# A change to a kernel

A Trainium2 kernel in raw Bass. Each change is traced through the code before it is run; then its result is given, and at the end why.

## The inputs

The reference program's inputs, by name, type and shape:

~~~text
x: float32 [16, 256, 256]
ctx_1024: float32 [16, 120, 256]
mask_BxSxS2_ik1: int32 [16, 256, 120]
L0_xattn_Wq: float32 [256, 256]
L0_xattn_Wkv: float32 [256, 512]
L0_ffn_W1: float32 [8, 256, 1024]
L0_ffn_b1: float32 [8, 1024]
L0_ffn_W2: float32 [8, 1024, 256]
L0_ffn_b2: float32 [8, 256]
L0_ffn_gate_W: float32 [256, 8]
L0_ffn_shared_W: float32 [256, 256]
L0_ffn_shared_b: float32 [256]
L0_ffn_gamma: float32 [256]
L0_ffn_beta: float32 [256]
L1_xattn_Wq: float32 [256, 256]
L1_xattn_Wk: float32 [256, 256]
L1_xattn_Wv: float32 [256, 256]
L1_ffn_weight: float32 [256, 256]
L1_ffn_bias: float32 [256]
~~~

## The kernel

This version passes the check below. Parts that the changes do not touch are left out, as marked.

~~~python
from contextlib import ExitStack
import numpy as np
import concourse.bass as bass
from concourse import mybir
from concourse.bass import IndirectOffsetOnAxis
F32 = mybir.dt.float32
BF16 = mybir.dt.bfloat16
I32 = mybir.dt.int32
U32 = mybir.dt.uint32
ALU = mybir.AluOpType
ACT = mybir.ActivationFunctionType
AX = mybir.AxisListType
P = 128
B, S, D = 16, 256, 256
TOK = B * S
TILES = TOK // P
KC = D // P
CTX = 120
# ... lines 19 to 21 left out
E, HID = 8, 1024
# ... lines 23 to 37 left out
def ge(eng, sem, value):
    if isinstance(value, int) and value <= 0:
        return
    eng.wait_ge(sem, value)
def ge_alone(eng, sem, value, met):
    if isinstance(value, int):
        ge(eng, sem, value)
        return
    eng.lower_val(value)
    eng.wait_ge(*met)
    eng.wait_ge(sem, value)
# ... lines 49 to 51 left out
        if debug is not None and name in debug:
# ... lines 53 to 60 left out
        def sb(name, shape, dt=F32, stack=outer):
            return stack.enter_context(nc.sbuf_tensor(name, shape, dt))
        def sem(name):
            return outer.enter_context(nc.semaphore(name))
# ... lines 65 to 89 left out
def attention_phase(nc, sem, ident, eps_c, shared, logits, w1_sb, s_w1, x, ctx, wq0, wkv0,
                    w1, gate_w, shared_w, shared_b, x2_d, xn2_d):
    st = ExitStack()
    with st:
        def sb(name, shape, dt=F32):
            return st.enter_context(nc.sbuf_tensor(name, shape, dt))
        def ps(name, shape, dt=F32):
            return st.enter_context(nc.psum_tensor(name, shape, dt))
# ... lines 98 to 106 left out
        xnT = sb("a_xnT", [P, KC, S])
# ... lines 108 to 115 left out
        pT = [sb(f"a_probsT{h}", [P, 4, P]) for h in range(2)]
# ... lines 117 to 135 left out
        v_ps = S_ps[0][0:CTX, 0, 0:D]
        k_ps = S_ps[0][:, 0, 0:KC * CTX].rearrange("p (k n) -> p k n", k=KC)
        ctxT_ps = S_ps[0][:, 1, 0:KC * CTX].rearrange("p (k n) -> p k n", k=KC)
# ... lines 139 to 161 left out
        s_v = sem("a_v_ready")
# ... lines 163 to 195 left out
        def exists(n, limit=TILES):
            return not isinstance(n, int) or 0 <= n < limit
        with nc.Block() as block:
            @block.sync
            def _(sp):
# ... lines 201 to 247 left out
                for u in range(2):
                    sp.wait_ge(s_x2st[u], 16 * B)
                    sp.wait_ge(s_xn2st[u], 16 * B)
            @block.gpsimd
            def _(pool):
# ... lines 253 to 273 left out
                def ln1(b):
# ... lines 275 to 283 left out
                    pool.tensor_scalar(a, a, 1.5, None, ALU.add).then_inc(s_nt1, 1)
                    pool.wait_ge(s_nt1, 4 * b + 3)
                    pool.tensor_tensor(a, a, y1[:], ALU.mult).then_inc(s_nt1, 1)
                def ln2(t):
# ... lines 288 to 296 left out
                    pool.tensor_scalar(a, a, 1.5, None, ALU.add).then_inc(s_nt2, 1)
# ... lines 298 to 309 left out
                def body(b):
                    if exists(b + 1, B):
                        ln1(b + 1)
                    if exists(2 * b - 1):
                        ln2(2 * b - 1)
                    if exists(b + 1, B):
                        key_blocks(b + 1)
                    ln2(2 * b)
# ... lines 318 to 320 left out
            def _(pe):
# ... lines 322 to 356 left out
                def scores(u, h):
                    for r in range(2):
                        rows = slice(64 * r, 64 * r + 64)
                        i = pe.matmul(S_ps[h][:, r, 0:4 * CTX], qT[rows, h, u * P:(u + 1) * P],
                                      kbd[rows, h].rearrange("p j c -> p (j c)"),
                                      start=True, stop=True)
                    i.then_inc(s_S, 1)
# ... lines 364 to 370 left out
                def weigh(t, q):
                    pe.wait_ge(s_T, 4 * t + q + 1)
                    for j in range(4):
                        i = pe.matmul(O_ps[VB * j:VB * (j + 1), q * P:(q + 1) * P],
                                      vaug[0:CTX, 4 * q + j, :], pT[q % 2][0:CTX, j, :],
                                      start=True, stop=True, skip_group_check=True)
                    i.then_inc(s_pv, 1)
# ... lines 378 to 402 left out
                def body(b):
                    for u in range(2):
# ... lines 405 to 408 left out
                        else:
                            pe.wait_ge(s_v, b + 1)
# ... lines 411 to 427 left out
                        if u == 0:
                            pe.wait_ge(s_v, b + 1)
# ... lines 430 to 450 left out
            def _(dve):
# ... lines 452 to 473 left out
                def less_max(t, h):
# ... lines 475 to 481 left out
                    dve.tensor_tensor(
                        pr[h][:].rearrange("p (r j) c -> p r j c", r=2), sc,
                        mx[h][:].rearrange("p (r j) -> p r j", r=2).unsqueeze(3)
                        .broadcast_to([P, 2, 4, CTX]), ALU.subtract).then_inc(s_sub, 1)
                def combine(t, u):
# ... lines 487 to 497 left out
                    dve.tensor_tensor(x2[u][:], x2[u][:], xres[u][:], ALU.add).then_inc(s_x2, 1)
                    dve.wait_ge(s_x2, t + 1)
                    dve.bn_stats(bn2[:], x2[u][:]).then_inc(s_bn2, 1)
                    ge_alone(dve, s_bn2, t + 1, (s_sbb, 16))
                    dve.bn_aggr(mv2[:], bn2[:]).then_inc(s_st2, 1)
# ... lines 503 to 534 left out
            def _(act):
# ... lines 536 to 539 left out
                def guess1(b):
                    act.wait_ge(s_st1, b + 1)
                    act.activation(y1[:], mv1[:, :, 1], ACT.Ln, bias=eps_c[:]).then_inc(s_ln1, 1)
                    act.wait_ge(s_ln1, b + 1)
                    act.activation(y1[:], y1[:], ACT.Exp, scale=-0.5).then_inc(s_y1, 1)
                def guess2(t):
                    act.wait_ge(s_st2, t + 1)
                    act.activation(y2[:], mv2[:, 1:2], ACT.Ln, bias=eps_c[:]).then_inc(s_ln2, 1)
                    act.wait_ge(s_ln2, t + 1)
                    act.activation(y2[:], y2[:], ACT.Exp, scale=-0.5).then_inc(s_y2, 1)
                def keep_inputs(b):
                    act.wait_ge(s_xnT_p, b + 1)
                    act.copy(xnT[:], xnT_ps).then_inc(s_xnT, 1)
                    act.wait_ge(s_ctxT_p, b + 1)
                    act.copy(ctxT[:], ctxT_ps).then_inc(s_ctxT, 1)
                def keep_projected(b):
                    act.wait_ge(s_k_p, b + 1)
                    ge(act, s_kbd, b)
                    act.copy(kT[:], k_ps).then_inc(s_k, 1)
                    act.wait_ge(s_q_p, b + 1)
                    act.copy(qT[:], q_ps).then_inc(s_q, 1)
                def keep_values(b):
                    act.wait_ge(s_v_p, b + 1)
                    ge(act, s_pv, 8 * b)
                    act.copy(vaug[0:CTX, :, 0:DH], v_ps.rearrange("p (h v) -> p h v", v=DH)
                             ).then_inc(s_v, 1)
                def exponents(t, h):
                    act.wait_ge(s_sub, 2 * t + h + 1)
                    act.activation(pr[h][:], pr[h][:], ACT.Exp, scale=DH ** -0.5
                                   ).then_inc(s_exp, 1)
# ... lines 570 to 574 left out
                def keep_oT(t):
                    act.wait_ge(s_pv, 4 * t + 4)
                    ge(act, s_ob, t)
                    act.copy(oT[:].rearrange("p q n -> p (q n)"), O_ps[:, :]).then_inc(s_oT, 1)
# ... lines 579 to 618 left out
def routing_phase(nc, sem, w2_sb, w2, s_w2, shared, logits, weights12, gather_idx,
                  scatter_idx, tile_expert, sh_d):
    st = ExitStack()
    with st:
        def sb(name, shape, dt=F32):
            return st.enter_context(nc.sbuf_tensor(name, shape, dt))
        def ps(name, shape, dt=F32):
            return st.enter_context(nc.psum_tensor(name, shape, dt))
# ... lines 627 to 650 left out
        nt = [sb(f"r_ntiles{i}", [P, E]) for i in range(5)]
# ... lines 652 to 669 left out
        s_g = sem("r_shared_gelu")
# ... lines 671 to 678 left out
        s_v = sem("r_onehots_used")
        s_val = sem("r_values_psum")
        with nc.Block() as block:
# ... lines 682 to 701 left out
            def _(dve):
# ... lines 703 to 739 left out
                src = 0
                n = 1
                while n < TILES:
# ... lines 743 to 745 left out
                    src = 1 - src
# ... lines 747 to 753 left out
                while n < E:
                    c = nt[k]
                    dve.tensor_copy(c[:, 0:n], src_n[:, 0:n])
                    done(dve.tensor_tensor(c[:, n:], src_n[:, n:], src_n[:, 0:E - n], ALU.add))
                    src_n, n, k = c, 2 * n, k + 1
                last_tile = src_n
                start = nt[4]
                done(dve.tensor_tensor(start[:], last_tile[:], nt[0][:], ALU.subtract))
                done(dve.tensor_scalar(start[:], start[:], float(P), None, ALU.mult))
                done(dve.tensor_tensor(pos[:], total[:], c_all, ALU.subtract))
                done(dve.tensor_tensor(pos[:], pos[:], W_ps[:].rearrange("p (t e) -> p t e", e=E),
                                       ALU.add))
                done(dve.tensor_tensor(pos[:], pos[:], start[:].unsqueeze(1)
                                       .broadcast_to([P, TILES, E]), ALU.add))
                for k in range(2):
                    done(dve.tensor_tensor(tmp[:], pos[:], oh[k][:], ALU.mult))
                    done(dve.tensor_reduce(posk[:, :, k], tmp[:], AX.X, ALU.add))
# ... lines 771 to 776 left out
                with dve.Fori(0, TILES) as t:
                    for k in range(2):
                        dve.wait_ge(s_v, 2 * t + k + 1)
# ... lines 780 to 787 left out
                done(dve.tensor_tensor(ends[:], last_tile[:].unsqueeze(1).broadcast_to([P, NS, E]),
                                       iota_f[:, 0:NS].unsqueeze(2).broadcast_to([P, NS, E]),
                                       ALU.is_le))
                done(dve.tensor_reduce(te[:], ends[:], AX.X, ALU.add))
# ... lines 792 to 794 left out
                done(dve.scalar_tensor_tensor(out=val[:], in0=V_ps[:, 1, :], scalar=float(2 * P),
                                              in1=val2[:], op0=ALU.mult, op1=ALU.add))
                done(dve.tensor_scalar(val_i[:], val[:], -1.0, 0.0, ALU.add, ALU.max))
# ... lines 798 to 800 left out
                done(dve.tensor_tensor(val2[:], val2[:], val[:], ALU.add))
                done(dve.tensor_scalar(scatter_idx[:, 0:NS], val2[:], -1.0, None, ALU.add))
            @block.scalar
            def _(act):
# ... lines 805 to 809 left out
                for n in range(2):
                    act.activation(shared[:, n * half:(n + 1) * half],
                                   shared[:, n * half:(n + 1) * half], ACT.Gelu).then_inc(s_g, 1)
            @block.tensor
            def _(pe):
# ... lines 815 to 818 left out
                pe.sem_inc(s_v, 2)
# ... lines 820 to 823 left out
                add_values(0, start=True, stop=False).then_inc(s_v, 1)
                pe.wait_ge(s_lo, 2)
                add_values(1, start=False, stop=False).then_inc(s_v, 1)
                with pe.Fori(1, TILES - 1) as t:
                    for k in range(2):
                        pe.wait_ge(s_lo, 2 * t + k + 1)
                        add_values(k, start=False, stop=False).then_inc(s_v, 1)
                pe.wait_ge(s_lo, 2 * TILES - 1)
                add_values(0, start=False, stop=False).then_inc(s_v, 1)
# ... lines 833 to 835 left out
            def _(sp):
                half = TILES // 2
                for n in range(2):
                    sp.wait_ge(s_g, n + 1)
# ... lines 840 to 844 left out
def expert_phase(nc, sem, ident, w1_sb, w2_sb, b1_bc, b2_bc, s_w1, s_w2, s_b12, b1, b2,
                 gather_idx, scatter_idx, tile_expert, xn2_d, y_d):
    st = ExitStack()
    with st:
        def sb(name, shape, dt=F32):
            return st.enter_context(nc.sbuf_tensor(name, shape, dt))
        def ps(name, shape, dt=F32):
            return st.enter_context(nc.psum_tensor(name, shape, dt))
# ... lines 853 to 861 left out
        H_ps = ps("b_H", [P, HID])
        hT_ps = ps("b_hT", [P, HID])
        x_ps = ps("b_xT", [P, D])
        y_ps = ps("b_Y", [P, D])
# ... lines 866 to 877 left out
        s_y = sem("b_y_ready")
# ... lines 879 to 887 left out
        with nc.Block() as block:
# ... lines 889 to 895 left out
            def _(pool):
                def gather(n, i):
                    ge_alone(pool, s_xT_p, n - 1, (s_b12, 32))
                    ge(pool, s_x[i], 8 * (n - i))
                    pool.tensor_copy(gi[i][:], gather_idx[:, bass.ds(n, 1)]).then_inc(s_gi, 1)
                    ge_alone(pool, s_gi, n + 1, (s_b12, 32))
                    pool.indirect_dma_start(xg[i][:], None, xn2_d, IndirectOffsetOnAxis(gi[i][:], 0)
                                            ).then_inc(s_x[i], 16)
                def scatter(n, i):
                    ge_alone(pool, s_y_st[i], 8 * (n - i), (s_b12, 32))
                    pool.tensor_copy(si[i][:], scatter_idx[:, bass.ds(n, 1)]).then_inc(s_si, 1)
                    ge_alone(pool, s_si, n + 1, (s_b12, 32))
                    ge(pool, s_y, n + 1)
# ... lines 909 to 913 left out
                def body(n, i, first, last):
                    if not (isinstance(n, int) and n >= NS - 2):
                        gather(n + 2, i)
                    if not first:
                        scatter(n - 1, 1 - i)
                    if last:
                        scatter(n, i)
# ... lines 921 to 924 left out
            def _(pe):
                def turn_rows(n, i):
                    pe.wait_ge(s_x[i], 8 * (n - i) + 16)
                    ge(pe, s_xT, n)
                    for k in range(KC):
                        j = pe.transpose(x_ps[:, k * P:(k + 1) * P], xg[i][:, k * P:(k + 1) * P],
                                         ident[:])
                    j.then_inc(s_xT_p, 1)
# ... lines 933 to 947 left out
                def second_product(n, e):
                    ge(pe, s_y, n)
# ... lines 950 to 958 left out
                turn_rows(0, 0)
# ... lines 960 to 963 left out
                turn_rows(1, 1)
                def body(n, i, first, last):
# ... lines 966 to 972 left out
                    if not last:
                        first_product(n + 1, 1, e)
                        if not (isinstance(n, int) and n == NS - 2):
                            turn_rows(n + 2, i)
# ... lines 977 to 979 left out
            def _(dve):
                def bias_hidden(n, h, e):
                    dve.wait_ge(s_h_p, 2 * n + h + 1)
                    ge(dve, s_hT_p, 2 * n - 1 + h)
                    dve.tensor_tensor(hid[:, h * HH:(h + 1) * HH], H_ps[:, h * HH:(h + 1) * HH],
                                      b1_bc[:, bass.ds(e * HID + h * HH, HH)], ALU.add
# ... lines 986 to 991 left out
                def finish(n, i, e):
                    dve.wait_ge(s_y_p, n + 1)
                    ge(dve, s_y_st[i], 8 * (n - i))
                    dve.tensor_tensor(y[i][:], y_ps[:], b2_bc[:, bass.ds(e * D, D)], ALU.add
                                      ).then_inc(s_y, 1)
# ... lines 997 to 1003 left out
                def body(n, i, first, last):
                    keep_hiddenT(n, 0)
                    keep_hiddenT(n, 1)
                    if not last:
                        e = expert_of(n + 1)
                        bias_hidden(n + 1, 0, e)
                        bias_hidden(n + 1, 1, e)
                    finish(n, i, expert_of(n))
                tiles(dve, body)
            @block.scalar
            def _(act):
# ... lines 1015 to 1018 left out
                def keep_rowsT(n):
                    act.wait_ge(s_xT_p, n + 1)
                    ge(act, s_h_p, 2 * n)
                    act.copy(xT[:], x_ps[:]).then_inc(s_xT, 1)
# ... lines 1023 to 1026 left out
                def body(n, i, first, last):
                    if not last:
                        gelu(n + 1, 0)
                        gelu(n + 1, 1)
                        if not (isinstance(n, int) and n == NS - 2):
                            keep_rowsT(n + 2)
                tiles(act, body)
def second_phase(nc, sem, ident, eps_c, weights12, x2_d, sh_d, y_d, ctx, mask, gamma, beta,
                 wq1, wk1, wv1, ffn_w, ffn_b, out):
    st = ExitStack()
    with st:
        def sb(name, shape, dt=F32):
            return st.enter_context(nc.sbuf_tensor(name, shape, dt))
        def ps(name, shape, dt=F32):
            return st.enter_context(nc.psum_tensor(name, shape, dt))
        T2 = [P, 2, D]
# ... lines 1043 to 1048 left out
        fw = sb("c_fw", T2)
        fwd = sb("c_fwd", T2)
# ... lines 1051 to 1053 left out
        fb = sb("c_fb", [P, D])
        yk = [sb(f"c_yk{i}", [P, 2, 2, D]) for i in range(2)]
        sh = [sb(f"c_sh{i}", T2) for i in range(2)]
        x2 = [sb(f"c_x2_{i}", T2) for i in range(2)]
        w12 = [sb(f"c_w12_{i}", [P, 2, 2]) for i in range(2)]
        acc = sb("c_acc", T2)
        nrm = sb("c_nrm", T2)
        x3 = [sb(f"c_x3_{i}", T2) for i in range(2)]
# ... lines 1062 to 1069 stand in the diff
        bias = sb("c_bias", [P, 2, CTX])
        z = sb("c_z", [P, 2, CTX])
        nmax = sb("c_nmax", [P, 2])
        pr = sb("c_probs", [P, 2, CTX])
        psum_ = sb("c_prob_sum", [P, 2])
        rs = sb("c_rs", [P, 2])
        pT = sb("c_probsT", [P, 2, P])
        x4 = [sb(f"c_x4_{i}", T2) for i in range(2)]
        xn4 = sb("c_xn4", T2)
# ... lines 1079 to 1081 left out
        vq = sb("c_vq", T2)
        ex = sb("c_exp", T2)
        mg = sb("c_magic", T2)
        sq = sb("c_shifted", T2)
# ... lines 1086 to 1107 stand in the diff
        pT_ps = zp_ps[0:CTX, 256:512].rearrange("p (u n) -> p u n", u=2)
        o_ps = ps("c_o_ps", T2)
        xdT_ps = ps("c_xdT_ps", [P, 2, KC, P])
        f_ps = ps("c_f_ps", T2)
        s_w = sem("c_attention_weights")
        s_fw = sem("c_ffn_weight")
        s_vec = sem("c_vectors")
# ... lines 1115 to 1128 left out
        s_ctxT_p = sem("c_ctxT_psum")
        s_ctxT = sem("c_ctxT_ready")
        s_g_p = sem("c_g_psum")
        s_g = sem("c_g_ready")
        s_v_p = sem("c_v_psum")
        s_v = sem("c_v_ready")
# ... lines 1135 to 1140 left out
        s_z_p = sem("c_z_psum")
        s_z1 = sem("c_z_kept")
        s_z2 = sem("c_z_masked")
        s_mx = sem("c_max_ready")
        s_e = sem("c_probs_ready")
        s_pT_p = sem("c_probsT_psum")
        s_pT = sem("c_probsT_ready")
# ... lines 1148 to 1153 stand in the diff
        s_vq = sem("c_vq_ready")
        s_ex = sem("c_exponents")
        s_mg = sem("c_magic_ready")
        s_sq = sem("c_shifted_ready")
# ... lines 1158 to 1161 left out
        s_f_p = sem("c_ffn_psum")
        s_x4b = sem("c_x4_bias")
        s_o = sem("c_out_ready")
# ... lines 1165 to 1176 stand in the diff
        def block_maxima(dve, src, n):
            dve.tensor_reduce(am[:], src.rearrange("p u (g c) -> p (u g) c", c=BLK), AX.X,
                              ALU.max, apply_absolute_value=True).then_inc(s_am, 1)
        def scales(dve, n):
            dve.wait_ge(s_am, n + 1)
            ge(dve, s_xd, n)
            dve.tensor_scalar(sc[:], am[:], 1.0 / QMAX, TINY, ALU.mult, ALU.max
                              ).then_inc(s_sc, 1)
        def reciprocal_scales(dve, n):
            dve.wait_ge(s_sc, n + 1)
            dve.reciprocal(rsc[:], sc[:]).then_inc(s_rsc, 1)
        def blocks(a):
            return a[:].rearrange("p u (g c) -> p (u g) c", c=BLK)
        def per_block(a):
            return a[:].unsqueeze(2).broadcast_to([P, 2 * NB, BLK])
        def to_blocks(pool, src, n):
            pool.wait_ge(s_rsc, n + 1)
            ge(pool, s_sq, n)
            pool.tensor_tensor(blocks(vq), src, per_block(rsc), ALU.mult).then_inc(s_vq, 1)
        def exponents(dve, n):
            dve.wait_ge(s_vq, n + 1)
            dve.tensor_scalar(ex[:].bitcast(U32), vq[:].bitcast(U32), 0x7F800000, None,
                              ALU.bitwise_and).then_inc(s_ex, 1)
        def magic(dve, n):
            dve.wait_ge(s_ex, n + 1)
            dve.tensor_scalar(mg[:], ex[:], 1.0, ROUND3, ALU.max, ALU.mult).then_inc(s_mg, 1)
        def shift(dve, n):
            dve.wait_ge(s_mg, n + 1)
            dve.scalar_tensor_tensor(out=sq[:], in0=vq[:], scalar=TIE, in1=mg[:], op0=ALU.add,
                                     op1=ALU.add).then_inc(s_sq, 1)
        def shift_back(dve, n):
            dve.wait_ge(s_sq, n + 1)
            dve.tensor_tensor(rq[:], sq[:], mg[:], ALU.subtract).then_inc(s_rq, 1)
        def scale_back(dve, dst, n):
# ... lines 1211 to 1234 stand in the diff
            pool.tensor_scalar(c, g["mv"][:, :, 1], EPS, -0.5, ALU.add, ALU.mult
                               ).then_inc(g["s_nt"], 1)
            pool.wait_ge(g["s_nt"], 5 * n + 1)
            pool.tensor_tensor(a, a, c, ALU.mult).then_inc(g["s_nt"], 1)
            ge_alone(pool, g["s_nt"], 5 * n + 2, (s_vec, 48))
            pool.tensor_scalar(a, a, 1.5, None, ALU.add).then_inc(g["s_nt"], 1)
            pool.wait_ge(g["s_nt"], 5 * n + 3)
# ... lines 1242 to 1253 stand in the diff
                def rows(a, b):
                    return a[bass.ds(b * S, S), :].rearrange("(u p) d -> p u d", p=P)
                def load(n, i):
# ... lines 1257 to 1261 left out
                    sp.dma_start(sh[i][:], rows(sh_d, n)).then_inc(s_sh[i], 16)
                    ge(sp, s_x3, n - 1)
                    sp.dma_start(x2[i][:], rows(x2_d, n)).then_inc(s_x2[i], 16)
                def load_attention(n, i):
                    ge(sp, s_ctxT_p, n - 1)
                    sp.dma_start(ctx_t[i][0:CTX, :], ctx[bass.ds(n, 1)]
# ... lines 1268 to 1273 left out
                for dst, src in ((gam, gamma), (bet, beta), (fb, ffn_b)):
                    sp.dma_start(dst[:], src.partition_broadcast(P)).then_inc(s_vec, 16)
                load_attention(0, 0)
                for dst, src in ((wk, wk1), (wq, wq1), (wv, wv1)):
                    sp.dma_start(dst[:], src.rearrange("(k p) n -> p k n", p=P)).then_inc(s_w, 16)
                def body(n, i):
# ... lines 1280 to 1288 stand in the diff
            def _(pool):
                def keep_weights(n, i):
                    ge(pool, s_a2, n - 1)
                    pool.tensor_copy(w12[i][:], weights12[:, bass.ds(2 * n, 2), :]
                                     ).then_inc(s_w12, 1)
                def add_beta(n, i):
                    pool.wait_ge(s_x2[i], 8 * (n - i) + 16)
                    if isinstance(n, int) and n == 0:
                        pool.wait_ge(s_vec, 48)
                    pool.tensor_tensor(x2[i][:], x2[i][:],
# ... lines 1299 to 1305 stand in the diff
                    ge_alone(pool, s_keep, n + 1, (s_vec, 48))
                    pool.tensor_scalar(bias[:], keep[:], -MASKED, MASKED, ALU.mult, ALU.add
# ... lines 1308 to 1336 stand in the diff
                def add_second(n, i):
                    dve.wait_ge(s_a1, n + 1)
                    for u in range(2):
                        a = dve.scalar_tensor_tensor(out=acc[:, u, :], in0=yk[i][:, u, 1, :],
                                                     scalar=w12[i][:, u, 1:2], in1=acc[:, u, :],
                                                     op0=ALU.mult, op1=ALU.add)
                    a.then_inc(s_a2, 1)
                def add_shared(n, i):
                    dve.wait_ge(s_a2, n + 1)
                    dve.wait_ge(s_sh[i], 8 * (n - i) + 16)
                    dve.scalar_tensor_tensor(out=acc[:], in0=sh[i][:], scalar=0.5, in1=acc[:],
                                             op0=ALU.mult, op1=ALU.add).then_inc(s_acc, 1)
# ... lines 1349 to 1355 stand in the diff
                    ge(dve, s_mb, n)
                    dve.tensor_scalar(keep[:], mk[i][:], 0.0, None, ALU.not_equal
                                      ).then_inc(s_keep, 1)
                def scaled(n):
                    dve.wait_ge(s_z_p, n + 1)
                    ge(dve, s_e, n)
                    dve.scalar_tensor_tensor(out=z[:], in0=z_ps, scalar=float(D) ** -0.5,
                                             in1=keep[:], op0=ALU.mult, op1=ALU.mult
                                             ).then_inc(s_z1, 1)
                def masked(n):
                    dve.wait_ge(s_z1, n + 1)
                    dve.wait_ge(s_mb, n + 1)
                    dve.tensor_tensor(z[:], z[:], bias[:], ALU.add).then_inc(s_z2, 1)
# ... lines 1369 to 1371 left out
                def probs_sums(n):
                    dve.wait_ge(s_e, n + 1)
                    dve.reciprocal(rs[:], psum_[:]).then_inc(s_rs, 1)
                def attended(n, i):
# ... lines 1376 to 1392 stand in the diff
                reciprocal_scales(dve, 0)
                exponents(dve, 0)
                magic(dve, 0)
                shift(dve, 0)
# ... lines 1397 to 1458 stand in the diff
                def keep_xnT(n):
                    act.wait_ge(s_xnT_p, n + 1)
                    ge(act, s_z_p, n)
                    act.copy(xnT[:], xnT_ps[:]).then_inc(s_xnT, 1)
                def keep_context(n):
# ... lines 1464 to 1476 stand in the diff
                    ge(act, s_rs, n)
                    for u in range(2):
                        a = act.activation(pr[:, u, :], z[:, u, :], ACT.Exp, bias=nmax[:, u:u + 1],
                                           accum_out=psum_[:, u:u + 1])
                    a.then_inc(s_e, 1)
                def keep_probsT(n):
                    act.wait_ge(s_pT_p, n + 1)
                    ge(act, s_o_p, n)
                    act.copy(pT[0:CTX], pT_ps).then_inc(s_pT, 1)
                def keep_xdT(n):
                    act.wait_ge(s_xdT_p, n + 2)
                    ge(act, s_f_p, n)
                    act.copy(xdT[:], xdT_ps[:]).then_inc(s_xdT, 1)
                load_exp_and_log(nc, act)
                act.wait_ge(s_wT_p, 1)
                act.copy(wkT[:], xnT_ps[:]).then_inc(s_wT, 1)
                act.wait_ge(s_wT_p, 2)
                act.copy(wqT[:], w_ps[:]).then_inc(s_wT, 1)
# ... lines 1495 to 1532 stand in the diff
                def turn_quantised(src, n):
                    pe.wait_ge(s_xd, n + 1)
                    if isinstance(n, int) and n == 1:
                        pe.wait_ge(s_wdT, 1)
                    elif not isinstance(n, int) or n > 1:
                        pe.wait_ge(s_xdT, n - 1)
                    for u in range(2):
                        for k in range(KC):
                            j = pe.transpose(xdT_ps[:, u, k, :], src[:, u, k * P:(k + 1) * P],
                                             ident[:])
                    j.then_inc(s_xdT_p, 1)
                def linear(n):
                    pe.wait_ge(s_xdT, n + 1)
                    ge(pe, s_o, n)
                    for u in range(2):
                        for k in range(KC):
                            j = pe.matmul(f_ps[:, u, :], xdT[:, u, k, :], wdT[:, k, :],
                                          start=(k == 0), stop=(k == KC - 1))
                    j.then_inc(s_f_p, 1)
                def turn_weights(dst, src):
                    for m in range(KC):
                        for k in range(KC):
                            j = pe.transpose(dst[:, m, k * P:(k + 1) * P],
                                             src[:, k, m * P:(m + 1) * P], ident[:])
                    j.then_inc(s_wT_p, 1)
                def weights_product():
                    pe.wait_ge(s_wT, 2)
                    for k in range(KC):
                        for m in range(KC):
                            j = pe.matmul(o_ps[:, k, :], wkT[:, m, k * P:(k + 1) * P],
                                          wqT[:, m, :], start=(m == 0), stop=(m == KC - 1))
                    j.then_inc(s_kq_p, 1)
                def turn_context(n, i):
                    pe.wait_ge(s_ctx[i], 8 * (n - i) + 16)
                    ge(pe, s_ctxT, n)
                    for k in range(KC):
                        j = pe.transpose(ctxT_ps[:, k, :], ctx_t[i][0:CTX, k * P:(k + 1) * P],
# ... lines 1570 to 1576 stand in the diff
                            j = pe.transpose(xnT_ps[:, k, u * P:(u + 1) * P],
                                             xn3[:, u, k * P:(k + 1) * P], ident[:])
                    j.then_inc(s_xnT_p, 1)
                def project(n):
# ... lines 1581 to 1583 left out
                    ge(pe, s_g, n)
                    for m in range(KC):
                        for k in range(KC):
                            j = pe.matmul(g_ps[:, m, :], wkq[:, k, m * P:(m + 1) * P],
                                          ctxT[:, k, :], start=(k == 0), stop=(k == KC - 1))
                    j.then_inc(s_g_p, 1)
                    ge(pe, s_v, n)
                    for k in range(KC):
# ... lines 1592 to 1604 stand in the diff
                    pe.wait_ge(s_e, n + 1)
                    ge(pe, s_pT, n)
# ... lines 1607 to 1618 stand in the diff
                turn_weights(xnT_ps, wk)
# ... lines 1620 to 1641 stand in the diff
        "L0_ffn_shared_b", "L0_ffn_gamma", "L0_ffn_beta", "L1_xattn_Wq", "L1_xattn_Wk",
        "L1_xattn_Wv", "L1_ffn_weight", "L1_ffn_bias"]
def kernel(**inputs):
# ... lines 1645 to 1656 left out
    return r.results[0]["result"].reshape(B, S, D)
~~~

## The check

Each version is built for the chip and then run in the instruction-level simulator with its race detector on. The run must end, and the outputs must be finite and agree with the reference within bounds. A version can fail by a data race, a semaphore race, a deadlock, NaN or inf, wrong values, a read of memory that it has not written, or a refusal by the build. The simulator fills memory that was never written with NaN and refuses most reads of bytes that still belong to an earlier tile. The race detector takes semaphore waits and drains, with what follows from them, as order. Queue order serves between TensorE's matmuls and transposes, except in the row-tile case below; on another engine it does not order a compute instruction's write after an earlier compute instruction's read, whatever the distance. It also counts as data races, when nothing orders them, two engines on one PSUM bank and 32-partition quadrant, reads included; two matmuls from different row tiles of one tiling mode into one bank and quadrant; and two Pool instructions in which different Q7 cores both read or both write the same 16 partitions, the cores being counted from each operand's start partition. A wait on an engine's compute instruction covers its earlier compute instructions. Most reads of SBUF or PSUM bytes last written under another tensor's name are refused, padding included.

## Change 1, to the kernel above

~~~diff
--- before.py
+++ after.py
@@ -1062,8 +1062,8 @@
         xn3 = sb("c_xn3", T2)
         ctx_t = [sb(f"c_ctx{i}", [P, D]) for i in range(2)]
         ctxT = sb("c_ctxT", [P, KC, CTX])
-        gT = sb("c_gT", [P, KC, CTX])
-        vv = sb("c_v", [P, D])
+        gT = [sb(f"c_gT{i}", [P, KC, CTX]) for i in range(2)]
+        vv = [sb(f"c_v{i}", [P, D]) for i in range(2)]
         xnT = sb("c_xnT", [P, KC, S])
         mk = [sb(f"c_mask{i}", [P, 2, CTX], I32) for i in range(2)]
         keep = sb("c_keep", [P, 2, CTX])
@@ -1086,22 +1086,23 @@
         rq = sb("c_rounded", T2)
         xd = sb("c_xd", T2)
         xdT = sb("c_xdT", [P, 2, KC, P])
-        x4b = sb("c_x4b", T2)
+        x4b = [sb(f"c_x4b{i}", T2) for i in range(2)]
         o = sb("c_out", T2)
         ln = {}
-        for n in ("l", "m", "q"):
-            ln[n] = dict(bn=sb(f"c_{n}bn", [P, 2, 6]), mv=sb(f"c_{n}mv", [P, 2, 2]),
-                         y=sb(f"c_{n}y", [P, 2]), nt=sb(f"c_{n}nt", [P, 2, 2]),
-                         nb=sb(f"c_{n}nb", [P, 2]),
-                         s_st=sem(f"c_{n}_stats"),
-                         s_y=sem(f"c_{n}_guess"), s_nt=sem(f"c_{n}_newton"),
-                         s_n=sem(f"c_{n}_normalised"))
-        L, M, Q = ln["l"], ln["m"], ln["q"]
+        for n, cols in (("l", 2), ("r", 4)):
+            ln[n] = dict(bn=sb(f"c_{n}bn", [P, cols, 6]), mv=sb(f"c_{n}mv", [P, cols, 2]),
+                         y=sb(f"c_{n}y", [P, cols]), nt=sb(f"c_{n}nt", [P, cols, 2]),
+                         nb=sb(f"c_{n}nb", [P, cols]),
+                         s_y=sem(f"c_{n}_guess"), s_nt=sem(f"c_{n}_newton"))
+        L, R = ln["l"], ln["r"]
+        s_st = {g: sem(f"c_{g}_stats") for g in ("l", "x3", "x4")}
+        s_n = {g: sem(f"c_{g}_normalised") for g in ("l", "x3", "x4")}
         xnT_ps = ps("c_xnT_ps", [P, KC, S])
         w_ps = ps("c_w_ps", [P, KC, D])
-        kv_ps = ps("c_kv_ps", [P, 512])
-        ctxT_ps = kv_ps[:, 0:KC * CTX].rearrange("p (k c) -> p k c", k=KC)
-        v_ps = kv_ps[0:CTX, D:2 * D]
+        ctxT_ps = w_ps[:].rearrange("p k d -> p (k d)")[:, 0:KC * CTX
+                                                        ].rearrange("p (k c) -> p k c", k=KC)
+        v_bank = ps("c_v_ps", [P, 512])
+        v_ps = v_bank[0:CTX, 0:D]
         g_ps = ps("c_g_ps", [P, KC, CTX])
         zp_ps = ps("c_zp_ps", [P, 512])
         z_ps = zp_ps[:, 0:2 * CTX].rearrange("p (u c) -> p u c", u=2)
@@ -1148,6 +1149,7 @@
         s_o_p = sem("c_attn_psum")
         s_rs = sem("c_rs_ready")
         s_x4 = sem("c_x4_ready")
+        s_mv = sem("c_norms_cleared")
         s_am = sem("c_amax_ready")
         s_sc = sem("c_scale_ready")
         s_rsc = sem("c_rscale_ready")
@@ -1165,12 +1167,12 @@
         s_ost = sem("c_out_stored")
         s_wdT = sem("c_wdT_ready")
         def batches(eng, body):
-            for n in range(4):
+            for n in range(5):
                 body(n, n % 2)
             with eng.Fori(0, (B - 6) // 2) as g:
-                body(2 * g + 4, 0)
                 body(2 * g + 5, 1)
-            for n in range(B - 2, B + 3):
+                body(2 * g + 6, 0)
+            for n in range(B - 1, B + 4):
                 body(n, n % 2)
         def exists(n):
             return not isinstance(n, int) or 0 <= n < B
@@ -1211,24 +1213,22 @@
             dve.wait_ge(s_rq, n + 1)
             ge(dve, s_xdT_p, n)
             dve.tensor_tensor(blocks(dst), blocks(rq), per_block(sc), ALU.mult).then_inc(s_xd, 1)
-        def stats(dve, g, src, n):
+        def stats(dve, g, col, of, src):
             for u in range(2):
-                i = dve.bn_stats(g["bn"][:, u, :], src[:, u, :])
-            i.then_inc(g["s_st"], 1)
-        def mean_var(dve, g, n):
-            ge_alone(dve, g["s_st"], 2 * n + 1, (s_vec, 48))
+                i = dve.bn_stats(g["bn"][:, col + u, :], src[:, u, :])
+            i.then_inc(s_st[of], 1)
+        def mean_var(dve, g, col, of, n):
+            ge_alone(dve, s_st[of], 2 * n + 1, (s_vec, 48))
             for u in range(2):
-                i = dve.bn_aggr(g["mv"][:, u, :], g["bn"][:, u, :])
-            i.then_inc(g["s_st"], 1)
+                i = dve.bn_aggr(g["mv"][:, col + u, :], g["bn"][:, col + u, :])
+            i.then_inc(s_st[of], 1)
         def guess(act, g, n):
-            act.wait_ge(g["s_st"], 2 * n + 2)
             act.activation(g["y"][:], g["mv"][:, :, 1], ACT.Ln, bias=eps_c[:]
                            ).then_inc(g["s_y"], 1)
             act.wait_ge(g["s_y"], 2 * n + 1)
             act.activation(g["y"][:], g["y"][:], ACT.Exp, scale=-0.5).then_inc(g["s_y"], 1)
         def newton(pool, g, n):
             a, c = g["nt"][:, :, 0], g["nt"][:, :, 1]
-            ge(pool, g["s_n"], n)
             pool.wait_ge(g["s_y"], 2 * n + 2)
             pool.tensor_tensor(a, g["y"][:], g["y"][:], ALU.mult)
             pool.tensor_scalar(g["nb"][:], g["mv"][:, :, 0], -1.0, None, ALU.mult)
@@ -1242,12 +1242,13 @@
             pool.tensor_tensor(a, a, g["y"][:], ALU.mult).then_inc(g["s_nt"], 1)
             pool.wait_ge(g["s_nt"], 5 * n + 4)
             pool.tensor_tensor(g["nb"][:], a, g["nb"][:], ALU.mult).then_inc(g["s_nt"], 1)
-        def normalise(act, g, dst, src, n):
+        def normalise(act, g, col, of, dst, src, n):
             act.wait_ge(g["s_nt"], 5 * n + 5)
             for u in range(2):
                 i = act.activation(dst[:, u, :], src[:, u, :], ACT.Identity,
-                                   bias=g["nb"][:, u:u + 1], scale=g["nt"][:, u, 0:1])
-            i.then_inc(g["s_n"], 1)
+                                   bias=g["nb"][:, col + u:col + u + 1],
+                                   scale=g["nt"][:, col + u, 0:1])
+            i.then_inc(s_n[of], 1)
         with nc.Block() as block:
             @block.sync
             def _(sp):
@@ -1280,9 +1281,9 @@
                     if exists(n + 1):
                         load(n + 1, 1 - i)
                         load_attention(n + 1, 1 - i)
-                    if exists(n - 3):
-                        sp.wait_ge(s_o, n - 2)
-                        sp.dma_start(rows(out, n - 3), o[:]).then_inc(s_ost, 16)
+                    if exists(n - 4):
+                        sp.wait_ge(s_o, n - 3)
+                        sp.dma_start(rows(out, n - 4), o[:]).then_inc(s_ost, 16)
                 batches(sp, body)
                 sp.wait_ge(s_ost, 16 * B)
             @block.gpsimd
@@ -1299,7 +1300,7 @@
                                        bet[:].unsqueeze(1).broadcast_to(T2), ALU.add
                                        ).then_inc(s_x2b, 1)
                 def times_gamma(n):
-                    pool.wait_ge(L["s_n"], n + 1)
+                    pool.wait_ge(s_n["l"], n + 1)
                     pool.tensor_tensor(nrm[:], nrm[:], gam[:].unsqueeze(1).broadcast_to(T2),
                                        ALU.mult).then_inc(s_gm, 1)
                 def mask_bias(n):
@@ -1308,29 +1309,31 @@
                                        ).then_inc(s_mb, 1)
                 def add_bias(n, i):
                     pool.wait_ge(s_x4, n + 1)
-                    ge(pool, s_o, n)
-                    pool.tensor_tensor(x4b[:], x4[i][:], fb[:].unsqueeze(1).broadcast_to(T2),
+                    ge(pool, s_o, n - 1)
+                    pool.tensor_tensor(x4b[i][:], x4[i][:], fb[:].unsqueeze(1).broadcast_to(T2),
                                        ALU.add).then_inc(s_x4b, 1)
+                pool.memset(R["mv"][:], 1.0).then_inc(s_mv, 1)
                 keep_weights(0, 0)
                 to_blocks(pool, blocks(fw), 0)
+                add_beta(0, 0)
                 def body(n, i):
                     if exists(n + 1):
                         keep_weights(n + 1, 1 - i)
                     if exists(n - 1):
                         mask_bias(n - 1)
                     if exists(n):
-                        add_beta(n, i)
+                        ge(pool, s_n["l"], n)
                         newton(pool, L, n)
+                        times_gamma(n)
                     if exists(n - 2):
                         to_blocks(pool, blocks(xn4), n - 1)
-                    if exists(n):
-                        times_gamma(n)
-                    if exists(n - 2):
                         add_bias(n - 2, i)
-                    if exists(n):
-                        newton(pool, M, n)
-                    if exists(n - 1):
-                        newton(pool, Q, n - 1)
+                    if exists(n + 1):
+                        add_beta(n + 1, 1 - i)
+                    if exists(n) or exists(n - 1):
+                        ge(pool, s_n["x3"], n)
+                        ge(pool, s_n["x4"], n - 1)
+                        newton(pool, R, n)
                 batches(pool, body)
             @block.vector
             def _(dve):
@@ -1349,7 +1352,7 @@
                 def residual(n, i):
                     dve.wait_ge(s_gm, n + 1)
                     dve.wait_ge(s_x2b, n + 1)
-                    ge(dve, M["s_n"], n - 1)
+                    ge(dve, s_n["x3"], n - 1)
                     dve.tensor_tensor(x3[i][:], nrm[:], x2[i][:], ALU.add).then_inc(s_x3, 1)
                 def mark(n, i):
                     dve.wait_ge(s_mk[i], 8 * (n - i) + 16)
@@ -1376,17 +1379,16 @@
                     dve.wait_ge(s_rs, n + 1)
                     dve.wait_ge(s_o_p, n + 1)
                     ge(dve, s_x4b, n - 1)
-                    ge(dve, Q["s_n"], n)
                     for u in range(2):
                         a = dve.scalar_tensor_tensor(out=x4[i][:, u, :], in0=o_ps[:, u, :],
                                                      scalar=rs[:, u:u + 1], in1=x3[i][:, u, :],
                                                      op0=ALU.mult, op1=ALU.add)
                     a.then_inc(s_x4, 1)
-                def finish(n):
+                def finish(n, i):
                     dve.wait_ge(s_f_p, n + 1)
                     dve.wait_ge(s_x4b, n + 1)
                     ge(dve, s_ost, 16 * n)
-                    dve.tensor_tensor(o[:], x4b[:], f_ps[:], ALU.add).then_inc(s_o, 1)
+                    dve.tensor_tensor(o[:], x4b[i][:], f_ps[:], ALU.add).then_inc(s_o, 1)
                 dve.wait_ge(s_fw, 16)
                 block_maxima(dve, fw[:], 0)
                 scales(dve, 0)
@@ -1397,62 +1399,61 @@
                 shift_back(dve, 0)
                 scale_back(dve, fwd, 0)
                 dve.wait_ge(s_vec, 48)
+                dve.wait_ge(s_mv, 1)
                 def body(n, i):
                     if exists(n):
                         add_second(n, i)
-                    if exists(n - 3):
-                        finish(n - 3)
+                    if exists(n - 4):
+                        finish(n - 4, i)
                     if exists(n):
                         add_shared(n, i)
-                    if exists(n - 2):
-                        dve.wait_ge(Q["s_n"], n - 1)
-                        block_maxima(dve, xn4[:], n - 1)
+                    if exists(n - 3):
+                        exponents(dve, n - 2)
                     if exists(n):
                         dve.wait_ge(s_acc, n + 1)
-                        stats(dve, L, acc, n)
-                    if exists(n - 2):
-                        scales(dve, n - 1)
+                        stats(dve, L, 0, "l", acc)
+                    if exists(n - 3):
+                        magic(dve, n - 2)
                     if exists(n):
-                        mean_var(dve, L, n)
-                    if exists(n - 2):
-                        reciprocal_scales(dve, n - 1)
+                        mean_var(dve, L, 0, "l", n)
+                    if exists(n - 3):
+                        shift(dve, n - 2)
+                        shift_back(dve, n - 2)
+                        scale_back(dve, xd, n - 2)
                     if exists(n - 1):
                         scaled(n - 1)
                         masked(n - 1)
-                    if exists(n - 2):
-                        exponents(dve, n - 1)
+                    if exists(n):
+                        mark(n, i)
                     if exists(n - 1):
                         row_maxima(n - 1)
                     if exists(n - 2):
-                        magic(dve, n - 1)
-                    if exists(n):
-                        mark(n, i)
-                    if exists(n - 2):
-                        shift(dve, n - 1)
+                        dve.wait_ge(s_n["x4"], n - 1)
+                        block_maxima(dve, xn4[:], n - 1)
+                        scales(dve, n - 1)
+                        reciprocal_scales(dve, n - 1)
                     if exists(n):
                         residual(n, i)
-                    if exists(n - 2):
-                        shift_back(dve, n - 1)
+                    if exists(n - 1):
+                        probs_sums(n - 1)
                     if exists(n):
                         dve.wait_ge(s_x3, n + 1)
-                        stats(dve, M, x3[i], n)
-                    if exists(n - 2):
-                        scale_back(dve, xd, n - 1)
+                        stats(dve, R, 0, "x3", x3[i])
+                    if exists(n - 1):
+                        attended(n - 1, 1 - i)
                     if exists(n):
-                        mean_var(dve, M, n)
+                        mean_var(dve, R, 0, "x3", n)
                     if exists(n - 1):
-                        probs_sums(n - 1)
-                        attended(n - 1, 1 - i)
                         dve.wait_ge(s_x4, n)
-                        stats(dve, Q, x4[1 - i], n - 1)
-                        mean_var(dve, Q, n - 1)
+                        stats(dve, R, 2, "x4", x4[1 - i])
+                        mean_var(dve, R, 2, "x4", n - 1)
                 batches(dve, body)
             @block.scalar
             def _(act):
                 def scale_first(n, i):
                     act.wait_ge(s_w12, n + 1)
                     act.wait_ge(s_yk[i], 8 * (n - i) + 16)
-                    ge(act, L["s_n"], n)
+                    ge(act, s_n["l"], n)
                     for u in range(2):
                         a = act.mul(acc[:, u, :], yk[i][:, u, 0, :], w12[i][:, u, 0:1])
                     a.then_inc(s_a1, 1)
@@ -1464,13 +1465,13 @@
                     act.wait_ge(s_ctxT_p, n + 1)
                     ge(act, s_v_p, n)
                     act.copy(ctxT[:], ctxT_ps).then_inc(s_ctxT, 1)
-                def keep_projected(n):
+                def keep_projected(n, i):
                     act.wait_ge(s_g_p, n + 1)
-                    ge(act, s_z_p, n)
-                    act.copy(gT[:], g_ps[:]).then_inc(s_g, 1)
+                    ge(act, s_z_p, n - 1)
+                    act.copy(gT[i][:], g_ps[:]).then_inc(s_g, 1)
                     act.wait_ge(s_v_p, n + 1)
-                    ge(act, s_o_p, n)
-                    act.copy(vv[0:CTX, :], v_ps).then_inc(s_v, 1)
+                    ge(act, s_o_p, n - 1)
+                    act.copy(vv[i][0:CTX, :], v_ps).then_inc(s_v, 1)
                 def exps(n):
                     act.wait_ge(s_mx, n + 1)
                     ge(act, s_pT_p, n)
@@ -1495,38 +1496,40 @@
                 act.wait_ge(s_kq_p, 1)
                 act.copy(wkq[:], o_ps[:]).then_inc(s_kq, 1)
                 scale_first(0, 0)
+                keep_context(0)
                 act.wait_ge(s_xdT_p, 1)
                 act.copy(wdT[:].rearrange("p k (u n) -> p u k n", u=2), xdT_ps[:]
                          ).then_inc(s_wdT, 1)
                 def body(n, i):
                     if exists(n - 1):
                         ge(act, s_xnT_p, n - 1)
-                        normalise(act, M, xn3, x3[1 - i], n - 1)
+                        normalise(act, R, 0, "x3", xn3, x3[1 - i], n - 1)
+                    if exists(n):
+                        act.wait_ge(s_st["l"], 2 * n + 2)
+                        guess(act, L, n)
+                    if exists(n - 1):
+                        keep_xnT(n - 1)
                     if exists(n - 2):
                         ge(act, s_vq, n - 1)
-                        normalise(act, Q, xn4, x4[i], n - 2)
-                    if exists(n - 1):
-                        keep_xnT(n - 1)
+                        normalise(act, R, 2, "x4", xn4, x4[i], n - 1)
                     if exists(n):
-                        guess(act, L, n)
-                        keep_context(n)
-                    if exists(n):
+                        keep_projected(n, i)
                         ge(act, s_x3, n)
-                        normalise(act, L, nrm, acc, n)
+                        normalise(act, L, 0, "l", nrm, acc, n)
                     if exists(n - 1):
                         exps(n - 1)
-                    if exists(n - 1):
                         keep_probsT(n - 1)
-                    if exists(n):
-                        keep_projected(n)
+                    if exists(n - 3):
+                        keep_xdT(n - 3)
                     if exists(n + 1):
                         scale_first(n + 1, 1 - i)
-                    if exists(n - 2):
-                        keep_xdT(n - 2)
+                        keep_context(n + 1)
                     if exists(n):
-                        guess(act, M, n)
+                        act.wait_ge(s_st["x3"], 2 * n + 2)
                     if exists(n - 1):
-                        guess(act, Q, n - 1)
+                        act.wait_ge(s_st["x4"], 2 * n)
+                    if exists(n) or exists(n - 1):
+                        guess(act, R, n)
                 batches(act, body)
             @block.tensor
             def _(pe):
@@ -1570,7 +1573,7 @@
                                          ident[0:CTX, 0:CTX])
                     j.then_inc(s_ctxT_p, 1)
                 def turn_rows(n):
-                    pe.wait_ge(M["s_n"], n + 1)
+                    pe.wait_ge(s_n["x3"], n + 1)
                     ge(pe, s_xnT, n)
                     for k in range(KC):
                         for u in range(2):
@@ -1592,13 +1595,13 @@
                         j = pe.matmul(v_ps, ctxT[:, k, :], wv[:, k, :],
                                       start=(k == 0), stop=(k == KC - 1))
                     j.then_inc(s_v_p, 1)
-                def scores(n):
+                def scores(n, i):
                     pe.wait_ge(s_g, n + 1)
                     pe.wait_ge(s_xnT, n + 1)
                     ge(pe, s_z1, n)
                     for u in range(2):
                         for k in range(KC):
-                            j = pe.matmul(z_ps[:, u, :], xnT[:, k, u * P:(u + 1) * P], gT[:, k, :],
+                            j = pe.matmul(z_ps[:, u, :], xnT[:, k, u * P:(u + 1) * P], gT[i][:, k, :],
                                           start=(k == 0), stop=(k == KC - 1))
                     j.then_inc(s_z_p, 1)
                 def turn_probs(n):
@@ -1607,12 +1610,12 @@
                     for u in range(2):
                         j = pe.transpose(pT_ps[:, u, :], pr[:, u, :], ident[:])
                     j.then_inc(s_pT_p, 1)
-                def weigh(n):
+                def weigh(n, i):
                     pe.wait_ge(s_pT, n + 1)
                     pe.wait_ge(s_v, n + 1)
                     ge(pe, s_x4, n)
                     for u in range(2):
-                        j = pe.matmul(o_ps[:, u, :], pT[0:CTX, u, :], vv[0:CTX, :],
+                        j = pe.matmul(o_ps[:, u, :], pT[0:CTX, u, :], vv[i][0:CTX, :],
                                       start=True, stop=True)
                     j.then_inc(s_o_p, 1)
                 pe.wait_ge(s_w, 48)
@@ -1620,22 +1623,23 @@
                 turn_weights(w_ps, wq)
                 weights_product()
                 turn_quantised(fwd, 0)
+                turn_context(0, 0)
                 def body(n, i):
-                    if exists(n - 1):
-                        turn_rows(n - 1)
-                    if exists(n):
-                        turn_context(n, i)
-                    if exists(n - 1):
-                        scores(n - 1)
                     if exists(n):
                         project(n)
                     if exists(n - 1):
+                        turn_rows(n - 1)
+                        scores(n - 1, 1 - i)
+                    if exists(n - 3):
+                        turn_quantised(xd, n - 2)
+                    if exists(n - 1):
                         turn_probs(n - 1)
+                    if exists(n + 1):
+                        turn_context(n + 1, 1 - i)
                     if exists(n - 1):
-                        weigh(n - 1)
-                    if exists(n - 2):
-                        turn_quantised(xd, n - 1)
-                        linear(n - 2)
+                        weigh(n - 1, 1 - i)
+                    if exists(n - 3):
+                        linear(n - 3)
                 batches(pe, body)
 _INS = ["x", "ctx_1024", "mask_BxSxS2_ik1", "L0_xattn_Wq", "L0_xattn_Wkv", "L0_ffn_W1",
         "L0_ffn_b1", "L0_ffn_W2", "L0_ffn_b2", "L0_ffn_gate_W", "L0_ffn_shared_W",
~~~

### Trace

1. The hunks in order.
- `gT`, `vv` and `x4b` become two-slot lists.
- Norm groups M and Q merge into R with 4 columns; `s_st` and `s_n` are keyed "l", "x3", "x4".
- `ctxT_ps` becomes a view of `w_ps`, columns 0:240; `v_ps` gets its own bank `c_v_ps`.
- New semaphore `s_mv`.
- `batches` runs n = 0..4, a loop over 5..14, then 15..19.
- `stats`, `mean_var` and `normalise` take a column; `guess` loses its `s_st` wait and `newton` its `s_n` wait.
- SP stores batch n-4.
- Pool: memset of `R["mv"]`, `add_beta` one batch early, one `newton(pool, R, n)`.
- DVE: `attended` loses `ge(dve, Q["s_n"], n)`; quantisation moves one trip later; `finish` reads `x4b[i]`.
- ACT and PE: `keep_context` and `turn_context` move one batch early with a prologue call each; slots `gT[i]`, `vv[i]`; `linear(n - 3)`.

2. Space and ranges. PSUM holds `xnT_ps`, `w_ps`, `v_bank`, `g_ps`, `zp_ps`, `o_ps`, `xdT_ps` and `f_ps`. Each is at most 2048 bytes per partition, so 8 banks as before, since `v_bank` replaces `kv_ps`. SBUF grows by about 4 KiB. The loop has (16-6)//2 = 5 trips, giving n = 5..14; inside it n-4 ≥ 1 and n+1 ≤ 15, so every `exists` it assumes is true. The memset is fp32 into SBUF, legal on Pool.

3. The new alias: `ctxT_ps` now lies in `w_ps`. Writers and readers of that bank in the prologue, up to the context transpose:
- PE: `turn_weights(w_ps, wq)`, s_wT_p = 2.
- ACT: `act.wait_ge(s_wT_p, 2)`, `act.copy(wqT[:], w_ps[:]).then_inc(s_wT, 1)`, s_wT = 2.
- PE: `weights_product` opens with `pe.wait_ge(s_wT, 2)`.
- PE: `turn_quantised(fwd, 0)`, then `turn_context(0, 0)` writes the bank.
Can the context transpose overwrite `wq` transposed before ACT has copied it? The wait for s_wT ≥ 2 stands earlier on PE's queue, so the copy has finished. Later trips: `turn_context(n)` has `ge(pe, s_ctxT, n)`, the copy of n-1. The view keeps the name `c_w_ps`, and `keep_context` reads only the 240 columns just written, after `s_ctxT_p`.

4. Prologue order for a cycle. ACT runs `scale_first(0, 0)`, then `keep_context(0)`, which needs s_ctxT_p ≥ 1, then waits `s_xdT_p` ≥ 1. PE gives s_xdT_p = 1 in `turn_quantised(fwd, 0)` with n = 0, which waits only on `s_xd` ≥ 1 from DVE's prologue, and then s_ctxT_p = 1. DVE's prologue needs Pool's `to_blocks(…, 0)`, which needs `s_rsc` from DVE. Nothing in DVE's or Pool's prologue waits on ACT, and PE's `pe.wait_ge(s_wT, 2)` asks only for copies that stand ahead of `scale_first(0, 0)` on ACT, so the chain completes.

5. Group R. `guess(act, R, n)` and `newton(pool, R, n)` run for n = 0..16, so s_y ends at 34 and s_nt at 85. `normalise` of x3 batch n-1 in trip n waits 5(n-1)+5 = 5n; x4 batch n-2 passes `n - 1` and waits the same count, matching `newton(R, n-1)`, whose columns 2:4 hold x4 batch n-2. At n = 17 the wait is 85, which is met. In trip 0 columns 2:4 of `mv` are unwritten by `bn_aggr`; the memset gives 1.0, DVE waits `s_mv`, and ACT waits `s_st["x3"]` ≥ 2 after that. Ln(1+eps) is finite. At n = 16 columns 0:2 keep batch 15's values.

6. Is `R["nt"]` overwritten early? `newton(R, n)` follows `ge(pool, s_n["x3"], n)` and `ge(pool, s_n["x4"], n - 1)`, both raised in ACT trip n by the two readers of newton n-1. At n = 16 the counts are 16 and 15, both reached.

7. Is `R["mv"]` rewritten under Pool's or ACT's reads of trip n-1? `mean_var(R, 0, "x3", n)` follows `residual(n)`, which waits `s_gm` ≥ n+1. `times_gamma(n)` stands after `newton(R, n-1)` on Pool, and a wait covers earlier instructions. For n = 16, `mean_var(R, 2, "x4", 15)` follows `probs_sums(15)`, waiting `s_e` ≥ 16; `exps(15)` follows `normalise(R, …, 15)`, which waited s_nt ≥ 80, the end of newton 15.

8. The wait removed from `attended`. `attended(m)` writes `x4[m%2]`, last read by `normalise` of x4 batch m-2 in ACT trip m. In DVE trip m+1, `dve.wait_ge(s_n["x4"], n - 1)` with n = m+1 asks for m, which covers batches up to m-1 and stands before `attended(n - 1, …)`. Pool's `add_bias(m-2)` is covered by `ge(dve, s_x4b, n - 1)`.

9. Quantisation, index q = batch+1. DVE trip n runs `exponents` to `scale_back` for q = n-2, then `block_maxima`, `scales`, `reciprocal_scales` for q = n-1.
- `sc`: `ge(dve, s_xd, n)` covers `scale_back(q-1)`.
- `am`: the previous `reciprocal_scales` waited `s_sc` ≥ q, closing the read by `scales(q-1)`.
- `rsc`: `exponents(q-1)` waited `s_vq` ≥ q.
- `vq`: `ge(pool, s_sq, n)` covers `shift(q-1)` from the same trip.
- `xn4`: `ge(act, s_vq, n - 1)` covers `to_blocks(n-2)` of Pool trip n-1, which followed `s_rsc`.
- `mg`: `shift_back(q-1)` is covered by `scale_back`'s wait on `s_rq`; `rq`: `scale_back(q-1)` is covered by `ge(dve, s_xd, n)` in `scales`.
- `xd`: `ge(dve, s_xdT_p, n)` covers `turn_quantised(xd, q-1)` of PE trip n-1.
Last values: q = 16 in trips 17 and 18, `linear(15)` in trip 18, `finish(15)` in trip 19.

10. Double slots. `gT[i]`: `ge(act, s_z_p, n - 1)` covers `scores(n-2)`. `vv[i]`: `ge(act, s_o_p, n - 1)` covers `weigh(n-2)`. `x4b[i]`: `add_bias(m)` waits `s_o` ≥ m-1, i.e. `finish(m-2)` early in DVE trip m+2; parities of n-2 and n-4 equal i. `o`: `ge(dve, s_ost, 16 * n)`, with the store of m-1 issued in SP trip m+3.

11. Bank `zp_ps`. `scores(m)` writes it; ACT's `keep_probsT(m-1)` read it. `weigh(m-1)` waited `s_pT` ≥ m in the previous PE trip, ahead of `scores(m)`. `turn_probs(m)` waits `s_e`, which follows `scaled(m)`. `ctxT` is rewritten by `keep_context(n+1)` after `ge(act, s_v_p, n)` = n+1, `project(n)`. The head of `project` (lines 1581 to 1583) is left out.

12. Cycles in trip n. PE `project(n)` needs only trip n-1. ACT normalises x3, guesses L (DVE's early `mean_var`), then `keep_xnT`; PE `scores`; DVE `scaled`, `masked`, `row_maxima`; ACT `keep_projected`, normalise L (Pool's `newton(L)`), `exps`. Pool `times_gamma(n)` then waits on ACT, and `to_blocks` waits `s_rsc`, which DVE gives before `residual(n)`. `residual(n)` needs `add_beta(n)` from Pool trip n-1. PE `turn_quantised(xd, n-2)` needs DVE's early `scale_back`; ACT `keep_xdT(n-3)` follows it. `keep_context(n+1)` needs `turn_context(n+1)`, placed before `weigh`. SP issues `load_attention(n+1)` after `ge(sp, s_x3, n)`, from DVE trip n-1. `mark(n)` waits `s_mb` ≥ n from early Pool trip n. Every wait points backwards; lines 1257 to 1261 and 1268 to 1273 are left out.

13. `acc`: `scale_first(n+1)` waits `s_n["l"]` ≥ n+1, whose `normalise` followed `stats`. `x3[i]`: `residual(n)` against `attended(n-2)`'s read is closed by `dve.wait_ge(s_x4, n)` in trip n-1.

14. No fault was found in the printed lines. The riskiest new accesses are the write of `turn_context(0, 0)` into `w_ps`, closed by `pe.wait_ge(s_wT, 2)`, and `attended` without its old wait, closed by `dve.wait_ge(s_n["x4"], n - 1)`. The forecast is a pass.

Verdict before the run: it passes the check (chance of passing: 77 in 100).

### Result

The version passed the check.

## Why change 1 passed

A near version failed with a data race:

~~~text
PsumBankConflict: PSUM bank conflict (core 0): Activation READ(c_kv_ps) and the earlier PE WRITE(c_kv_ps) both use PSUM bank 2, partitions 0-31, and nothing orders them: the earlier instruction is PE instruction #3318 and engine Activation is only synchronized with PE instructions through #3316.
Prior Instruction I-5562 :  PE Matmult out=[dt.float32@c_kv_ps_set+120:[[512, 128], [1, 120]]] in=[dt.float32@ident_set:[[128, 120], [1, 120]], dt.float32@c_ctx1_set+128:[[256, 120], [1, 128]]] start_tensor_calc=True stop_tensor_calc=True is_transpose=True tile_size=(128, 128) tile_position=(0, 0)  update:S[c_ctxT_psum]++1
[cut]
~~~

From that version to this one:

~~~diff
--- before.py
+++ after.py
@@ -1100,7 +1100,8 @@
         xnT_ps = ps("c_xnT_ps", [P, KC, S])
         w_ps = ps("c_w_ps", [P, KC, D])
-        kv_ps = ps("c_kv_ps", [P, 512])
-        ctxT_ps = kv_ps[:, 0:KC * CTX].rearrange("p (k c) -> p k c", k=KC)
-        v_ps = kv_ps[0:CTX, D:2 * D]
+        ctxT_ps = w_ps[:].rearrange("p k d -> p (k d)")[:, 0:KC * CTX
+                                                        ].rearrange("p (k c) -> p k c", k=KC)
+        v_bank = ps("c_v_ps", [P, 512])
+        v_ps = v_bank[0:CTX, 0:D]
         g_ps = ps("c_g_ps", [P, KC, CTX])
         zp_ps = ps("c_zp_ps", [P, 512])
~~~

The exposed place was the PSUM bank of `ctxT_ps`. The change moves `turn_context(n + 1, 1 - i)` into PE trip n, after `project(n)`, while ACT copies `v_ps` in `keep_projected(n, i)` of the same trip. `turn_context` has `ge(pe, s_ctxT, n)`, which for batch n+1 covers only `keep_context(n)`. `keep_projected` waits `act.wait_ge(s_v_p, n + 1)`, which covers PE only through `project(n)`. From trip 1 on, `turn_probs(n - 1)` stands between them on PE and waits `s_e` ≥ n, which `exps(n - 1)` raises after `keep_projected(n, i)` on ACT, so the pair is ordered there. In trip 0 `turn_probs` does not run, `turn_context(1, 1)` directly follows `project(0)`, and no printed wait orders the pair.

In the near version both views lay in `c_kv_ps`, columns 0:240 and 256:512. The message names a PE transpose of `c_ctx1` into `c_kv_ps` at +120, raising `c_ctxT_psum`, against an Activation read of bank 2; that read is the `v_ps` copy, since the only other printed Activation read of the tensor, `keep_context`, waits for the transpose, and `c_ctx1` is the slot that trip 0 transposes. The check counts two engines on one bank and quadrant as a race, and the Trainium skill, page "PSUM — Partial Sum Buffer", says such accesses collide on trn2 even at disjoint columns. The old kernel issued `turn_context(n, i)` before `project(n)`, and after `turn_rows(n - 1)`, whose wait on `M["s_n"]` ≥ n was met by a `normalise` in ACT trip n and so covered the `v_ps` copy of batch n-1 from ACT trip n-1.

This version separates them: `v_bank = ps("c_v_ps", [P, 512])`, and `ctxT_ps` inside `w_ps`. That bank's earlier reader, `act.copy(wqT[:], w_ps[:])`, is closed by `pe.wait_ge(s_wT, 2)` ahead of `turn_context(0, 0)`.

The trace in hindsight. Step 3 decided it: the only other printed users of `w_ps` finish before `pe.wait_ge(s_wT, 2)`, and later trips are closed by `ge(pe, s_ctxT, n)`. Step 2 counted `v_bank` as its own bank, but no step asked why the views were split or tested `turn_context(n + 1)` against the `v_ps` copy, the pair behind the near version's message. Steps 11 and 12 rested on left-out lines: the head of `project`, and parts of `load` and `load_attention`, including the mask load's wait. The pass settles those doubts for the simulator's check; the chip was not run.

To carry over. When a software-pipelining change moves a TensorE write one batch earlier, list every view that shares its PSUM bank and quadrant, disjoint columns included, and check that each other engine's access to those views, read or write, is ordered by a wait or sits in another bank or quadrant.
